# A change to a kernel

A Trainium2 kernel in raw Bass. Each change is traced through the code before it is run; then its result is given, and at the end why.

## The inputs

From the reference program:

~~~python
kernel_name = 'mk_adaln_d1_jaxref_r8_268de6'
~~~

The reference program's inputs, by name, type and shape:

~~~text
L0_attn_x: float32 [4, 512, 128]
L0_attn_norm_w: float32 [128]
L0_attn_in_w: float32 [512, 128]
L0_attn_in_b: float32 [512]
L0_attn_dwa_k: float32 [256, 1, 4]
L0_attn_dwa_b: float32 [256]
L0_attn_A: float32 [256, 16]
L0_attn_Bm: float32 [16, 256]
L0_attn_sym_k: float32 [256, 1, 9]
L0_attn_sym_b: float32 [256]
L0_attn_pw_w: float32 [256, 256]
L0_attn_pw_b: float32 [256]
L0_attn_ha_w: float32 [128, 256]
L0_attn_ha_b: float32 [128]
L0_attn_hb_w: float32 [128, 256]
L0_attn_hb_b: float32 [128]
L0_attn_fuse_w: float32 [256, 256]
L0_attn_fuse_b: float32 [256]
L0_attn_out_w: float32 [128, 256]
L0_attn_out_b: float32 [128]
L0_ffn_router_w: float32 [160, 128]
L0_ffn_expert_bias: float32 [160]
L0_ffn_w_gate: float32 [160, 64, 128]
L0_ffn_w_down: float32 [160, 128, 64]
L0_ffn_w_gate_shared: float32 [64, 128]
L0_ffn_w_down_shared: float32 [128, 64]
L0_c: float32 [4, 128]
L0_wmod: float32 [128, 768]
~~~

## The kernel

This version passes the check below. Parts that the changes do not touch are left out, as marked.

~~~python
from contextlib import ExitStack
import concourse.bass as bass
from concourse import mybir
F32 = mybir.dt.float32
F16 = mybir.dt.float16
ALU = mybir.AluOpType
ACT = mybir.ActivationFunctionType
AX = mybir.AxisListType
P = 128
B, L, D = 4, 512, 128
DI = 2 * D
ML = DI // P
DS, DC = 16, 4
KS = 9
PADL = KS // 2
NT = L // P
E, TOPK, INTER = 160, 8, 64
ROUTED_SCALE = 2.5
PAIRS = E // 2
WS = 16.0
ES = 64.0
CS = 16.0
YS = CS * ES
DUOS = PAIRS // 2
ALL = B * DUOS
HOLD = 2
LAG = 4
SRING = 4
GRING = 3
CRING = 4
AHEAD = 3
WCOLS = 1024
# ... lines 33 to 38 stand in the diff
V = {}
_at = 0
for _n, _w in (("norm_w", 1), ("in_b", 4), ("dwa_b", ML), ("sym_b", ML), ("pw_b", ML),
               ("ha_b", 1), ("hb_b", 1), ("dwa_k", ML * DC), ("sym_k", ML * KS), ("A", ML * DS), ("BmT", ML * DS),
               ("cT", B)):
    V[_n] = (_at, _w)
    _at += _w
NV = _at
M = {}
# ... lines 48 to 51 left out
    _at += _w
NM = _at
C = {}
_at = 0
for _n, _w in (("id", P), ("ones2", P), ("isym", L)):
# ... lines 57 to 82 stand in the diff
    att(0, "square")
    setup(3)
    att(0, "rms")
    setup(4)
    att(0, "hi")
    att(0, "low")
# ... lines 89 to 117 stand in the diff
    att(0, "ya1")
    setup(8)
    att(1, "square")
    att(1, "rms")
    att(0, "yb0")
    att(0, "yb1")
    att(0, "gy0")
    att(0, "gy1")
    att(1, "hi")
    att(1, "low")
    att(0, "o0")
    att(0, "o1")
    att(1, "turn")
    att(0, "x2")
# ... lines 132 to 158 stand in the diff
    att(0, "sum")
    att(1, "silu0")
    att(0, "cT")
# ... lines 162 to 181 stand in the diff
        duo(ALL + d)
    end(B - 1)
def build(nc, x, vecs, mats, wmod_d, outT_d, consts, rows, frow_d, symT, rsgT, sdT, idf_c, w_d, out):
    rowd = nc.dram_tensor("rows_mod", (1, (B - 1) * MODC), F32, kind="Internal").ap()
    cd = nc.dram_tensor("combine", (B, E, L), F32, kind="Internal").ap()
    with ExitStack() as ctx:
# ... lines 188 to 191 left out
        bank = [ctx.enter_context(nc.psum_tensor(f"bank{i}", [P, 512], F32)) for i in range(8)]
        TB, A1, A2, A3, A4, U0, U1, Y = bank
        TBh = TB[:].bitcast(F16)
        U = (U0, U1)
        w32 = sb("w32", [P, (PIECES + SHIFT) * WCOLS])
# ... lines 197 to 199 left out
        idf = sb("idf", [P, P])
# ... lines 201 to 205 left out
        wc_h, wc_l = sb("wc_h", [P, KS * DI], F16), sb("wc_l", [P, KS * DI], F16)
# ... lines 207 to 214 left out
        wo = sb("wo", [P, ML, D])
# ... lines 216 to 220 left out
        inb2, nws = sb("inb2", [P, ML]), sb("nws", [P, 1])
# ... lines 222 to 224 left out
        res = sb("res", [P, B * NT, D])
        t1, h = sb("t1", [P, NT, D]), sb("h", [P, NT, D])
        h0 = sb("h0", [P, NT, D])
        hr_h, hr_l = sb("hr_h", [P, NT, D], F16), sb("hr_l", [P, NT, D], F16)
        hnT = sb("hnT", [P, 2, L + 2 * PADL], F16)
        attw = sb("attw", [P, KS * DI])
        s32 = attw[:, 0:1024].rearrange("p (m l) -> p m l", m=ML)
        gate = attw[:, 1024:2048].rearrange("p (m l) -> p m l", m=ML)
# ... lines 233 to 236 left out
        pr, key, cw = (sb(n, [P, NT, E]) for n in ("pr", "key", "cw"))
# ... lines 238 to 242 left out
        ve, rstd, nb, mhalf, eps5 = (sb(n, [P, B * NT]) for n in ("ve", "rstd", "nb", "mhalf", "eps5"))
        ms, mse, rms, ve2, rstd2, nb2, eps6 = (sb(n, [P, NT]) for n in ("ms", "mse", "rms", "ve2", "rstd2", "nb2", "eps6"))
# ... lines 245 to 266 left out
        def v(name, i=0, n=1):
            at = V[name][0] + i
            return vec[:, at:at + n]
        def m(name, i=0, n=None):
            at, w = M[name]
            return mat[:, at + i:at + (w if n is None else i + n)]
        def k(name, rows=P):
            at, w = C[name]
# ... lines 275 to 286 left out
        ld_w = [sem(f"ld_w{i}") for i in range(PIECES)]
# ... lines 288 to 293 left out
        def modr(c, j, n=NT):
            return mod[:, c:c + 1, j * D:(j + 1) * D].broadcast_to([P, n, D])
        def staged(i):
            return w32[:, (i + SHIFT) * WCOLS:(i + SHIFT + 1) * WCOLS]
        def high(i, at=0, n=WCOLS):
            return w16[:, i * 2 * WCOLS + at:i * 2 * WCOLS + at + n]
        def low(i, at=0, n=WCOLS):
            return w16[:, (i * 2 + 1) * WCOLS + at:(i * 2 + 1) * WCOLS + at + n]
        def pair(J, q, kind):
# ... lines 303 to 310 stand in the diff
        @block.sync
        def _(sp):
            sp.dma_start(vec[:], vecs).then_inc(s["ld_vec"], 16)
            xv = x.rearrange("b (n p) d -> b p n d", p=P)
            def load_chunk(c):
                sp.dma_start(res[:, c * NT:(c + 1) * NT], xv[c]).then_inc(s[f"x_in{c}"], 16)
            load_chunk(0)
            sp.dma_start(wmod, wmod_d).then_inc(s["ld_wmod"], 16)
            sp.dma_start(mat[:, 0:NM], mats).then_inc(s["ld_mat"], 16)
            sp.dma_start(symr, symT.broadcast_to([P, KS * DI])).then_inc(s["ld_sym"], 16)
            sp.dma_start(idf[:], idf_c).then_inc(s["ld_idf"], 16)
            sp.dma_start(cst[:], consts).then_inc(s["ld_cst"], 16)
            sp.dma_start(outT[:], outT_d.rearrange("p (m d) -> p m d", m=ML)).then_inc(s["ld_outT"], 16)
            sp.dma_start(brow[:], rows.broadcast_to([P, E + D])).then_inc(s["ld_rows"], 16)
            sp.dma_start(frow, frow_d).then_inc(s["ld_frow"], 16)
            for c in range(1, B):
# ... lines 327 to 341 stand in the diff
                    sp.wait_ge(s["c_out"], 32 * (c + 1))
                if J >= CRING:
                    sp.wait_ge(s["gm"], J - CRING + 1)
                else:
                    sp.wait_ge(s["fold3"], 1)
                    sp.wait_ge(s["fold2"], 1)
                    sp.wait_ge(s["wb_ps"], 1)
                of = cd[c, 4 * d:4 * d + 4, :].rearrange("(h q) t -> h (q t)", h=2).rearrange("(o h) k -> o h k", o=1)
                sp.dma_start(cr[J % CRING], of.broadcast_to([INTER, 2, 2 * L]))\
                    .then_inc(ld_c[J % CRING], 16)
            def att(c, n):
                if n == "zmv":
                    if c:
                        sp.wait_ge(s["y_ps"], 2 * c)
                    else:
                        sp.wait_ge(s["zs_zero"], 1)
                        sp.wait_ge(s["zs_one"], 1)
                    sp.wait_ge(s["zh_set"], c + 1)
                    sp.wait_ge(s["zl_set"], c + 1)
                    for q in range(DC):
                        w = slice(32 * q, 32 * q + DS)
                        sp.dma_start(zs[w], zp[w, :, q:q + L]).then_inc(s["z_mv"], 16)
                elif n == "c_out":
                    sp.wait_ge(s["cT_set"], 2 * c + 1)
                    sp.dma_start(cd[c, 0:P, :], cT0[:]).then_inc(s["c_out"], 16)
                    sp.wait_ge(s["cT_set"], 2 * c + 2)
                    sp.dma_start(cd[c, P:E, :], cT1[:]).then_inc(s["c_out"], 16)
            def duo(J):
                if J == 0:
                    for i in range(AHEAD):
                        load(i)
                if J + AHEAD < ALL:
                    load(J + AHEAD)
# ... lines 375 to 381 stand in the diff
            g = nc.gpsimd
            g.memset(hnT[:, :, 0:PADL], 0.0).then_inc(s["pads"], 1)
            g.memset(hnT[:, :, PADL + L:], 0.0).then_inc(s["pads"], 1)
            g.memset(mhalf[:], -0.5).then_inc(s["eps_set"], 1)
            g.memset(eps5[:], 1e-5).then_inc(s["eps_set"], 1)
            g.memset(eps6[:], 1e-6).then_inc(s["eps_set"], 1)
            pool.wait_ge(s["eps_set"], 3)
            def setup(n):
                if n == 1:
                    pool.wait_ge(s["pool_zero"], 1)
                    g.memset(onec[:, DS:DS + 1], 1.0).then_inc(s["one_set"], 1)
                    pool.wait_ge(s["ld_vec"], 16)
                    for mm in range(ML):
                        for q in range(DC):
                            g.tensor_copy(bm4[:, mm, 32 * q:32 * q + DS], v("BmT", mm * DS, DS))
                        for q in (0, 32):
                            g.tensor_scalar(scol[:, mm, q:q + KS], v("sym_k", mm * KS, KS), v("in_b", ML + mm), None,
                                            ALU.mult)
                            g.tensor_copy(scol[:, mm, q + KS:q + KS + 1], v("sym_b", mm))
                        last = g.tensor_copy(a1[:, mm, 32:32 + DS], v("A", mm * DS, DS))
                    last.then_inc(s["bm_set"], 1)
                elif n == 2:
                    g.memset(zp[:, :, 0:1], 0.0).then_inc(s["pads"], 1)
                    g.memset(zp[:, :, L + 1:], 0.0).then_inc(s["pads"], 1)
                    g.memset(zs[:], 0.0).then_inc(s["zs_zero"], 1)
                    pool.wait_ge(s["zs_zero"], 1)
                    g.memset(zs[0:32, 0], WS).then_inc(s["zs_one"], 1)
            def att(c, n):
                if n == "stat":
                    w = slice(c * NT, (B if c else 1) * NT)
                    pool.wait_ge(s["aggr"], c + 1)
                    g.tensor_tensor(ve[:, w], mv[:, w, 1], eps5[:, w], ALU.add).then_inc(s["ve_set"], 1)
                    pool.wait_ge(s["ve_set"], c + 1)
                    g.tensor_tensor(rstd[:, w], ve[:, w], mhalf[:, w], ALU.pow).then_inc(s["rstd_set"], 1)
                elif n == "rms":
                    pool.wait_ge(s["sq_set"], c + 1)
                    g.tensor_tensor(mse[:], ms[:], eps6[:], ALU.add).then_inc(s["mse_set"], 1)
                    pool.wait_ge(s["mse_set"], c + 1)
                    g.tensor_tensor(rms[:], mse[:], mhalf[:, 0:NT], ALU.pow).then_inc(s["rms_set"], 1)
                elif n == "rstd2":
                    pool.wait_ge(s["aggr2"], c + 1)
                    g.tensor_tensor(ve2[:], mv2[:, :, 1], eps5[:, 0:NT], ALU.add).then_inc(s["ve2_set"], 1)
                    pool.wait_ge(s["ve2_set"], c + 1)
                    g.tensor_tensor(rstd2[:], ve2[:], mhalf[:, 0:NT], ALU.pow).then_inc(s["rstd2_set"], 1)
            walk(setup, att, nothing, nothing, nothing)
        @block.scalar
        def _(act):
# ... lines 429 to 438 left out
            def setup(n):
                if n == 0:
                    act.wait_ge(s["ld_vec"], 16)
                    a(scb, v("cT", 0, B).rearrange("p (b o) -> p b o", o=1).broadcast_to([P, B, P]), ACT.Silu)\
                        .then_inc(s["scb_set"], 1)
                    act.wait_ge(s["pool_zero"], 1)
                    for mm in range(ML):
                        for q in range(DC):
                            last = a(ak[:, mm, 32 * q:32 * q + DS], v("A", mm * DS, DS), ACT.Identity,
                                     scale=v("dwa_k", mm * DC + q))
                    last.then_inc(s["ak_set"], 1)
                    rows_of(0)
                elif n == 2:
                    act.wait_ge(s["row_ps"], 1)
                    a(row4[:, 0:512], A1[0:B], ACT.Copy)
                    a(row4[:, 512:MODC], A2[0:B, 0:MODC - 512], ACT.Copy).then_inc(s["row_half"], 1)
                elif n == 4:
                    taps_hi(0)
                    taps_hi(1)
                elif n == 5:
                    taps_hi(2)
                    act.wait_ge(s["sc_ps"], 1)
                    a(rsym[0:32], A3[0:32, 0:DI], ACT.Copy, scale=ES)
                    a(tmp_h[32:64, 0], A3[32:64, 0:DI], ACT.Copy, scale=ES).then_inc(s["sc_hi"], 1)
                    act.wait_ge(s["winf_set"], 2)
                    a(win_h[:], winf[:, 0:DI], ACT.Copy).then_inc(s["win_hi"], 1)
                    act.wait_ge(s["nws_set"], 2)
                    act.wait_ge(s["fold2"], 1)
                    a(wz_h[:], A4[:, 0:P], ACT.Identity, scale=nws[:, 0:1]).then_inc(s["wz_hi"], 1)
                elif n == 7:
                    act.wait_ge(s["fold3"], 1)
                    a(waf_h[:], Y[:, 0:DI], ACT.Copy, scale=ES / WS).then_inc(s["waf_hi"], 1)
                    act.wait_ge(s["wb_ps"], 1)
                    a(wb[:].rearrange("p m o -> p (m o)"), TB[:], ACT.Copy, scale=ES).then_inc(s["wb_set"], 1)
                elif n == 8:
                    act.wait_ge(s["ld_rows"], 16)
                    a(rrtr[0:32], ebias[0:32], ACT.Copy, scale=ES)
                    a(tmp_h[32:64, 2, 0:E], ebias[32:64], ACT.Copy, scale=ES).then_inc(s["rr_set"], 1)
                    act.wait_ge(s["ld_rsg"], 16)
                    a(rsg_h[:], rsg[:], ACT.Copy, scale=ES).then_inc(s["rsg_hi"], 1)
                    act.wait_ge(s["ld_sd"], 16)
                    a(sdw[:], sdf[:], ACT.Copy, scale=YS).then_inc(s["sdw_set"], 1)
            def piece(i0, i1):
                for i in range(i0, i1):
                    act.wait_ge(ld_w[i], 16)
                    if i >= SHIFT:
# ... lines 485 to 498 stand in the diff
                    if c:
                        act.wait_ge(s["hnT_ps"], c)
                    for t in range(NT):
                        last = a(hr_h[:, t, :], h[:, t, :], ACT.Square, scale=D ** -0.5, accum_out=ms[:, t:t + 1])
                    last.then_inc(s["sq_set"], 1)
                elif n == "hi":
                    act.wait_ge(s["rms_set"], c + 1)
                    for t in range(NT):
                        a(hr_h[:, t, :], h[:, t, :], ACT.Identity, scale=rms[:, t:t + 1]).then_inc(s["hr_hi"], 1)
                elif n == "zh":
# ... lines 509 to 514 left out
                    a(zp[:, 0, 1:L + 1], A4[:], ACT.Identity, bias=zb[:, 0:1]).then_inc(s["zh_set"], 1)
                elif n == "hnT":
# ... lines 517 to 520 left out
                    a(hnT[:, :, PADL:PADL + L], TBh.rearrange("p (a l) -> p a l", a=2), ACT.Copy)\
                        .then_inc(s["hnT_set"], 1)
                elif n in ("silu0", "silu1"):
                    q = int(n[4])
                    if c:
# ... lines 526 to 545 stand in the diff
                elif n == "xh":
                    b = c % 2
                    act.wait_ge(s["h2T_ps"], c + 1)
                    if c >= 2:
                        act.wait_ge(s["up_ps"], 2 * DUOS * (c - 1))
                    a(x_h[b][:], TB[:], ACT.Copy).then_inc(s["xh_set"], 1)
                elif n == "prob":
                    if c:
                        act.wait_ge(s["cw_set"], c)
                    for q in range(2):
                        act.wait_ge(s["lg_ps"], 2 * c + q + 1)
                        a(pr[:, 2 * q:2 * q + 2, :], (A4, A3)[q][:, 0:2 * E].rearrange("p (n e) -> p n e", n=2),
                          ACT.Sigmoid, scale=1.0 / ES).then_inc(s["pr_set"], 1)
                elif n == "ss":
# ... lines 560 to 562 left out
                    a(ss32[:], TB[0:INTER, :], ACT.Silu, scale=1.0 / ES).then_inc(s["ss_set"], 1)
                elif n == "cT_sb":
                    if c:
                        act.wait_ge(s["c_out"], 32 * c)
                    act.wait_ge(s["cT_ps"], 2 * c + 1)
                    a(cT0[:], A4[:], ACT.Copy).then_inc(s["cT_set"], 1)
                    act.wait_ge(s["cT_ps"], 2 * c + 2)
                    a(cT1[:], A3[0:E - P, :], ACT.Copy).then_inc(s["cT_set"], 1)
            def duo(J):
                def silu(q):
                    act.wait_ge(s["up_ps"], 2 * J + q + 1)
                    a(sr[J % SRING][:, q * L:(q + 1) * L], U[q][:], ACT.Silu, scale=1.0 / ES).then_inc(s["s_done"], 1)
                if J < ALL:
                    if J >= SRING:
                        act.wait_ge(s["lo_set"], J - SRING + 1)
# ... lines 578 to 586 stand in the diff
                    if n >= GRING:
                        act.wait_ge(s["dn_ps"], n - GRING + 1)
                    elif n == 0:
                        act.wait_ge(s["row_ps"], 1)
                        act.wait_ge(s["rr_set"], 2)
# ... lines 592 to 594 left out
            def evict(c):
                act.wait_ge(s["dn_ps"], (c + 1) * DUOS)
                act.wait_ge(s["gb_set"], 4)
                if c:
                    act.wait_ge(s["yT_ps"], c)
                a(yT[:], Y[:], ACT.Identity, scale=gbc[:, c:c + 1]).then_inc(s["y_set"], 1)
            def end(c):
# ... lines 602 to 605 left out
        def _(dve):
            e = nc.vector
            def gains(rw, mag, sgn, done):
                e.tensor_scalar(rw[:, 1, :], rw[:, 1, :], 1.0, None, ALU.add).then_inc(done, 1)
                e.tensor_scalar(rw[:, 4, :], rw[:, 4, :], 1.0, None, ALU.add).then_inc(done, 1)
                e.tensor_scalar(sgn, rw[:, 2, :], 0.0, 2.0, ALU.is_ge, ALU.mult).then_inc(done, 1)
                dve.wait_ge(done, 3)
                e.scalar_tensor_tensor(out=mag, in0=sgn, scalar=-1.0, in1=rw[:, 2, :], op0=ALU.add, op1=ALU.mult)\
                    .then_inc(done, 1)
                dve.wait_ge(done, 4)
                e.tensor_scalar(mag, mag, 0.25, None, ALU.max).then_inc(done, 1)
                dve.wait_ge(done, 5)
                e.scalar_tensor_tensor(out=rw[:, 2, :], in0=sgn, scalar=-1.0, in1=mag, op0=ALU.add, op1=ALU.mult)\
                    .then_inc(done, 1)
            def taps(q):
                return slice(q * KS * DI // SYMQ, (q + 1) * KS * DI // SYMQ)
            def sym(q):
                w = symr[:, taps(q)].rearrange("p (t o) -> p t o", o=DI)
                e.tensor_tensor(w, w, over(winf[:, DI:], KS // SYMQ), ALU.mult).then_inc(s["sym_set"], 1)
# ... lines 625 to 628 left out
            def setup(n):
# ... lines 630 to 685 left out
            def gates():
                dve.wait_ge(s["gb_ps"], 1)
                e.tensor_scalar(gbs[:], TB[:, 0:B], 0.0, 2.0, ALU.is_ge, ALU.mult).then_inc(s["gb_set"], 1)
# ... lines 689 to 692 left out
                e.tensor_scalar(gbm[:], gbm[:], 0.25, 1.0 / YS, ALU.max, ALU.mult).then_inc(s["gb_set"], 1)
# ... lines 694 to 701 left out
            def att(c, n):
                tiles = slice(c * NT, c * NT + NT)
                xc = res[:, tiles, :]
                if n == "stat":
                    all_ = range(c, B if c else 1)
                    w = slice(c * NT, (all_[-1] + 1) * NT)
                    for i in all_:
                        dve.wait_ge(s[f"x_in{i}"], 16)
                        for t in range(i * NT, i * NT + NT):
                            last = e.bn_stats(st[:, t, :], res[:, t, :])
# ... lines 712 to 715 left out
                    last.then_inc(s["aggr"], 1)
                elif n == "nb":
                    w = slice(c * NT, (B if c else 1) * NT)
                    dve.wait_ge(s["rstd_set"], c + 1)
                    e.scalar_tensor_tensor(out=nb[:, w], in0=mv[:, w, 0], scalar=-1.0, in1=rstd[:, w], op0=ALU.mult,
# ... lines 721 to 741 stand in the diff
                    e.tensor_tensor(xc, t1[:], xc, ALU.add).then_inc(s["gx_set"], 1)
                    dve.wait_ge(s["gx_set"], c + 1)
                    dve.wait_ge(s["gob_set"], c + 1)
                    e.tensor_tensor(xc, over(gob[:], NT), xc, ALU.add).then_inc(s["base_set"], 1)
                elif n == "low":
                    if c:
                        dve.wait_ge(s["hnT_ps"], c)
                    for t in range(NT):
                        dve.wait_ge(s["hr_hi"], c * NT + t + 1)
                        last = e.scalar_tensor_tensor(out=hr_l[:, t, :], in0=h[:, t, :], scalar=rms[:, t:t + 1],
                                                      in1=hr_h[:, t, :], op0=ALU.mult, op1=ALU.subtract)
                    last.then_inc(s["hr_lo"], 1)
                elif n == "wo":
# ... lines 755 to 758 left out
                    e.scalar_tensor_tensor(out=wo[:], in0=outT[:], scalar=0.5 / ES, in1=modr(c, 2, ML),
                                           op0=ALU.mult, op1=ALU.mult).then_inc(s["wo_set"], 1)
                    dve.wait_ge(s["ld_rows"], 16)
                    if c:
                        dve.wait_ge(s["base_set"], c)
                    e.tensor_tensor(gob[:], outb, mod[:, c, 2 * D:3 * D], ALU.mult).then_inc(s["gob_set"], 1)
                elif n == "zl":
# ... lines 766 to 768 left out
                    e.scalar_tensor_tensor(out=zp[:, 1, 1:L + 1], in0=A4[:], scalar=zb[:, 0:1], in1=zp[:, 0, 1:L + 1],
                                           op0=ALU.add, op1=ALU.subtract).then_inc(s["zl_set"], 1)
                elif n in ("gy0", "gy1"):
                    q = int(n[2])
                    dve.wait_ge(s["gate_set"], c * ML + q + 1)
                    dve.wait_ge(s["y_ps"], c * ML + q + 1)
                    e.scalar_tensor_tensor(out=gate[:, q, :], in0=gate[:, q, :], scalar=1.0, in1=(A1, A2)[q][:],
                                           op0=ALU.add, op1=ALU.mult).then_inc(s["gy_set"], 1)
                elif n == "x2":
                    dve.wait_ge(s["o_ps"], 2 * c + 2)
                    dve.wait_ge(s["base_set"], c + 1)
                    e.tensor_tensor(xc, A3[:].rearrange("p (n d) -> p n d", d=D), xc, ALU.add).then_inc(s["x2_set"], 1)
                elif n == "bn":
                    dve.wait_ge(s["x2_set"], c + 1)
                    for t in range(NT):
                        last = e.bn_stats(st2[:, t, :], res[:, c * NT + t, :])
                    last.then_inc(s["stats2"], 1)
                    dve.wait_ge(s["stats2"], c + 1)
# ... lines 787 to 809 stand in the diff
                    if c >= 2:
                        dve.wait_ge(s["up_ps"], 2 * DUOS * (c - 1))
                    e.tensor_tensor(x_l[b][:], TB[:], x_h[b][:], ALU.subtract).then_inc(s["xl_set"], 1)
                elif n == "max":
                    if c == 0:
# ... lines 815 to 819 left out
                elif n == "swap":
# ... lines 821 to 824 left out
                elif n == "cw":
# ... lines 826 to 830 left out
                    e.tensor_reduce(sm[:], mx[:], AX.X, ALU.add).then_inc(s["sm_set"], 1)
                elif n == "sum":
                    dve.wait_ge(s["sm_set"], c + 1)
                    e.tensor_scalar(sme[:], sm[:], 1e-9, 1.0 / (ROUTED_SCALE * CS), ALU.add, ALU.mult).then_inc(s["sme_set"], 1)
# ... lines 835 to 838 left out
                    e.tensor_tensor(cw[:], cw[:], bc(rs[:], E), ALU.mult).then_inc(s["cn_set"], 1)
            def duo(J):
# ... lines 841 to 848 left out
            def end(c):
# ... lines 850 to 859 left out
        def _(pe):
            mm = nc.tensor.matmul
            turn = nc.tensor.transpose
            def split(dst, lhs, rhs, start=True, stop=True):
                (lh, ll), (rh, rl) = lhs, rhs
                mm(dst, lh, rh, start=start, stop=False)
                mm(dst, ll, rh, start=False, stop=False)
                return mm(dst, lh, rl, start=False, stop=stop)
# ... lines 868 to 870 left out
            def setup(n):
                if n == 0:
                    pe.wait_ge(s["ld_wmod"], 16)
                    pe.wait_ge(s["scb_set"], 1)
                    rows_of(0)
                    mm(TB[:, 0:B], wmod[:, MODC:], scb[:, :, 0]).then_inc(s["gb_ps"], 1)
                    mm(A1[0:B, :], scb[:, :, 0], wmod[:, 0:512])
                    mm(A2[0:B, 0:MODC - 512], scb[:, :, 0], wmod[:, 512:MODC]).then_inc(s["row_ps"], 1)
                elif n == 2:
                    pe.wait_ge(s["ld_mat"], 16)
                    pe.wait_ge(s["bm_set"], 1)
                    for q in range(ML):
                        mm(Y[:, 0:P], m("haT", q * P, P), bm4[:, q, :], start=(q == 0), stop=(q == ML - 1))
                    for q in range(ML):
                        mm(Y[:, P:P + DI], m("hbT", q * P, P), m("pw", q * DI, DI), start=(q == 0), stop=(q == ML - 1))
                    for q in range(ML):
                        last = mm(Y[:, 384:385], m("hbT", q * P, P), v("pw_b", q), start=(q == 0), stop=(q == ML - 1))
                    last.then_inc(s["fold1"], 1)
                    pe.wait_ge(s["ak_set"], 1)
                    for q in range(ML):
                        mm(A4[:, 0:P], m("inv", q * D, D), ak[:, q, :], start=(q == 0), stop=(q == ML - 1))
                    for q in range(ML):
                        mm(A4[:, P:P + 1], ak[:, q, :], v("in_b", ML + q), start=(q == 0), stop=False)
                    for q in range(ML):
                        last = mm(A4[:, P:P + 1], a1[:, q, :], v("dwa_b", q), start=False, stop=(q == ML - 1))
                    last.then_inc(s["fold2"], 1)
                    pe.wait_ge(s["ld_idf"], 16)
                    for q in range(ML):
                        last = turn(A3[0:64, q * P:(q + 1) * P], scol[:, q, :], idf[:])
                    last.then_inc(s["sc_ps"], 1)
                elif n == 6:
                    pe.wait_ge(s["fold1_sb"], 1)
                    pe.wait_ge(s["one_set"], 1)
                    pe.wait_ge(s["ld_frow"], 16)
                    mm(Y[:, 0:DI], gmat, m("fuseT", 0, DI), start=True, stop=False)
                    mm(Y[:, 0:DI], byc, m("fuseT", 0, DI), start=False, stop=False)
                    mm(Y[:, 0:DI], jbc, m("fuseT", DI, DI), start=False, stop=False)
                    mm(Y[:, 0:DI], onec, frow, start=False, stop=True).then_inc(s["fold3"], 1)
                    pe.wait_ge(s["hnT_set"], 1)
                    for q in range(ML):
                        last = mm(TB[:, q * DI:(q + 1) * DI], qmat[:, q * P:(q + 1) * P], m("fuseT", DI, DI))
                    last.then_inc(s["wb_ps"], 1)
            def taps(q, k0, i0, i1, w_h, w_l, bk, start, ready):
                for i in range(i0, i1):
                    if ready and i % (KS // SYMQ) == 0:
                        pe.wait_ge(s["wc_lo"], i // (KS // SYMQ) + 1)
                    w = slice(i * DI + q * P, i * DI + (q + 1) * P)
                    split(bk[:], (w_h[:, w], w_l[:, w]),
                          (hnT[:, 0, i + k0:i + k0 + L], hnT[:, 1, i + k0:i + k0 + L]),
                          start=start and i == i0, stop=False)
            def att(c, n):
                if n == "turn":
                    pe.wait_ge(s["ld_cst"], 16)
                    pe.wait_ge(s["hr_lo"], c + 1)
                    if c == 0:
# ... lines 926 to 953 stand in the diff
                    split(A4[:], (wz_h[:], wz_l[:]), (hnT[:, 0, PADL:PADL + L], hnT[:, 1, PADL:PADL + L])).then_inc(s["z_ps"], 1)
                elif n == "gate":
                    if c:
                        pe.wait_ge(s["cT_set"], 2 * c)
                    else:
                        pe.wait_ge(s["win_lo"], 1)
                    pe.wait_ge(s["zl_set"], c + 1)
                    for q in range(ML):
                        w = slice(q * P, (q + 1) * P)
                        split((A3, A4)[q][:], (win_h[:, w], win_l[:, w]),
                              (hnT[:, 0, PADL:PADL + L], hnT[:, 1, PADL:PADL + L])).then_inc(s["gate_ps"], 1)
                elif n in ("ya0", "ya1"):
# ... lines 966 to 981 left out
                elif n in ("o0", "o1"):
                    if n == "o0":
                        pe.wait_ge(s["gy_set"], c * ML + ML)
                        pe.wait_ge(s["wo_set"], c + 1)
                    for t in (0, 1) if n == "o0" else (2, 3):
                        w = slice(t * P, (t + 1) * P)
                        for i in range(ML):
# ... lines 989 to 1004 stand in the diff
                        pe.wait_ge(s["rr_set"], 2)
                        pe.wait_ge(s["rsg_lo"], 1)
                    pe.wait_ge(s["xl_set"], c + 1)
                    pe.wait_ge(s["gate_set"], c * ML + ML)
                    pe.wait_ge(s["zl_set"], 2 if c == 0 else c + 1)
                    for t in range(NT):
# ... lines 1011 to 1013 left out
                        dst = (A4, A3)[t // 2][:, t % 2 * E:(t % 2 + 1) * E]
                        mm(dst, k("ones2", 64), rrtr[:], start=True, stop=False)
                        b = c % 2
                        last = split(dst, (x_h[b][:, w], x_l[b][:, w]), (rsg_h[:, 0:E], rsg_l[:, 0:E]), start=False)
                        if t % 2:
                            last.then_inc(s["lg_ps"], 1)
                elif n == "shup":
                    pe.wait_ge(s["xl_set"], c + 1)
                    b = c % 2
                    split(TB[0:INTER, :], (rsg_h[:, E:], rsg_l[:, E:]), (x_h[b][:], x_l[b][:])).then_inc(s["sh_ps"], 1)
# ... lines 1024 to 1032 left out
            def duo(J):
# ... lines 1034 to 1037 left out
                if J < ALL and J % DUOS == 0:
                    pe.wait_ge(s["xl_set"], J // DUOS + 1)
                for q in range(2):
                    if J < ALL:
# ... lines 1042 to 1046 left out
                        split(U[q][:], pair(J, q, 0), (x_h[b][:], x_l[b][:])).then_inc(s["up_ps"], 1)
                    if n >= 0 and d == 0 and q == 0:
# ... lines 1049 to 1053 left out
                        pe.wait_ge(s["ss_set"], c + 1)
                        mm(Y[:], sdw[:], ss32[:], start=True, stop=False).then_inc(s["sd_ps"], 1)
                    if n >= 0:
                        if q == 0:
                            pe.wait_ge(s["lo_set"], n + 1)
                            if c == 0 and d % (PER // 2) == 0:
                                pe.wait_ge(s["w_lo"], 2 * (d // (PER // 2)) + 2)
                        w_ = slice(q * L, (q + 1) * L)
                        last = split(Y[:], pair(n, q, 1), (gh[n % GRING][:, w_], gl[n % GRING][:, w_]), start=False,
                                     stop=(d == DUOS - 1 and q == 1))
                        if q:
# ... lines 1065 to 1074 stand in the diff
                    last = turn(TB[:, t * P:(t + 1) * P], yT[:, t * P:(t + 1) * P], idf[:])
                last.then_inc(s["yT_ps"], 1)
            walk(setup, att, nothing, duo, end)
_W = "L0_attn_"
_F = "L0_ffn_"
def kernel(**inputs):
# ... lines 1081 to 1083 left out
    a = {n: np.asarray(t) for n, t in inputs.items()}
    def blocks(t):
        return np.concatenate(np.split(t.reshape(t.shape[0], -1), t.shape[0] // P), 1)
    w = {n[len(_W):]: t for n, t in a.items() if n.startswith(_W)}
    f = {n[len(_F):]: t for n, t in a.items() if n.startswith(_F)}
# ... lines 1089 to 1122 left out
~~~

## The check

Each version is built for the chip and then run in the instruction-level simulator with its race detector on. The run must end, and the outputs must be finite and agree with the reference within bounds. A version can fail by a data race, a semaphore race, a deadlock, NaN or inf, wrong values, a read of memory that it has not written, or a refusal by the build. The simulator fills memory that was never written with NaN and refuses most reads of bytes that still belong to an earlier tile. The race detector takes semaphore waits and drains, with what follows from them, as order. Queue order serves between TensorE's matmuls and transposes, except in the row-tile case below; on another engine it does not order a compute instruction's write after an earlier compute instruction's read, whatever the distance. It also counts as data races, when nothing orders them, two engines on one PSUM bank and 32-partition quadrant, reads included; two matmuls from different row tiles of one tiling mode into one bank and quadrant; and two Pool instructions in which different Q7 cores both read or both write the same 16 partitions, the cores being counted from each operand's start partition. A wait on an engine's compute instruction covers its earlier compute instructions. Most reads of SBUF or PSUM bytes last written under another tensor's name are refused, padding included.

## Change 1, to the kernel above

~~~diff
--- before.py
+++ after.py
@@ -33,6 +33,7 @@
 PIECES = 2 * PAIRS * P // WCOLS
 PER = WCOLS // P
 SHIFT = 2
+EARLY = 8
 SYMQ = 3
 SPLIT = 6
 MODC = 5 * D
@@ -57,26 +58,28 @@
     C[_n] = (_at, _w)
     _at += _w
 NCST = _at
-FIRST = {
-    0: ("ya0", "silu1"), 1: ("ya1",), 2: ("gate",), 3: ("tanh", "yb0"), 4: ("yb1", "gy0"), 5: ("gy1", "wo"),
-    6: ("base0",), 7: ("o0", "base1"), 8: ("o1",), 9: ("x2",), 10: ("bn",),
-    11: ("rstd2",), 12: ("t2",), 13: ("h2m",), 14: ("h2a",), 16: ("turn2",), 17: ("table", "xh"), 18: ("xl",),
-    20: ("logit", "shup"), 21: ("prob", "ss"), 22: ("max",), 23: ("swap", "cw"), 24: ("sum",), 26: ("cT",), 27: ("cT_sb",), 28: ("c_out",),
+REST = {
+    0: ("z",), 1: ("zh",), 2: ("zl",), 3: ("zmv", "wo"), 4: ("gate", "base0"), 5: ("ya0", "tanh0", "base1"), 6: ("ya1", "tanh1"),
+    7: ("yb0",), 8: ("yb1", "gy0"), 9: ("gy1",), 11: ("o0",), 12: ("o1",), 13: ("x2",), 14: ("bn",), 15: ("rstd2",), 16: ("nb2",),
+    17: ("t2a",), 18: ("t2b",), 19: ("h2m",), 20: ("h2a",), 22: ("turn2",), 23: ("xh",), 24: ("xl",), 26: ("logit", "shup"),
+    27: ("prob",), 28: ("ss",), 29: ("max",), 30: ("swap",), 31: ("cw",), 32: ("sum",), 34: ("cT",), 35: ("cT_sb", "c_out"),
 }
-LATER = {
-    0: ("turn",), 1: ("hnT",), 2: ("z", "conv0a"), 3: ("zh", "conv0b"), 4: ("zl", "conv0c"), 5: ("zmv", "conv1a", "silu0"),
-    6: ("conv1b",), 7: ("conv1c",), 8: ("gate", "silu1"), 9: ("ya0", "tanh"), 10: ("ya1", "wo"), 11: ("yb0",),
-    12: ("yb1", "gy0"), 13: ("gy1", "base0"), 14: ("base1",), 15: ("o0",), 16: ("o1",), 17: ("x2",), 18: ("bn",),
-    19: ("rstd2",), 20: ("t2",), 21: ("h2m",), 22: ("h2a",), 24: ("turn2",), 25: ("table", "xh"), 26: ("xl",), 28: ("logit", "shup"),
-    29: ("prob", "ss"), 30: ("max",), 31: ("swap", "cw"), 32: ("sum",), 34: ("cT",), 35: ("cT_sb", "c_out"),
+FRONT = {
+    7: ("t1a",), 8: ("t1b",), 10: ("hm",), 11: ("ha",), 12: ("square",), 13: ("rms",), 15: ("hi",), 16: ("low",), 18: ("turn",),
+    19: ("hnT",), 30: ("silu0",), 37: ("silu1",),
 }
-NORM = {31: ("t1",), 32: ("hm",), 33: ("ha",), 34: ("square",), 35: ("rms",), 36: ("hi",), 37: ("low",)}
+TAPS = {20: 1, 21: 1, 22: 1, 23: 1, 24: 1, 25: 1, 27: 2, 28: 2, 29: 1, 30: 1, 31: 1, 32: 1, 33: 1, 35: 1, 36: 1}
+PIECE_AT = [round(1 + 2.6 * i) for i in range(PIECES - 6)]
+def front(d):
+    done = sum(n for at, n in TAPS.items() if at < d)
+    return FRONT.get(d, ()) + tuple(f"conv{i // KS}:{i % KS}:{i % KS + 1}" for i in range(done, done + TAPS.get(d, 0)))
 def walk(setup, att, piece, duo, end):
     setup(0)
     att(0, "stat")
     att(0, "nb")
     setup(1)
-    att(0, "t1")
+    att(0, "t1a")
+    att(0, "t1b")
     att(0, "hm")
     att(0, "ha")
     setup(2)
@@ -89,29 +92,32 @@
     att(0, "turn")
     att(0, "hnT")
     setup(5)
-    att(0, "conv0a")
+    att(0, "conv0:0:3")
     setup(6)
     att(0, "z")
     att(0, "zh")
     att(0, "zl")
     att(0, "zmv")
-    att(0, "conv0b")
+    setup(20)
+    att(0, "conv0:3:6")
     setup(7)
-    att(0, "conv0c")
+    att(0, "conv0:6:9")
     att(0, "silu0")
     att(0, "wo")
     att(0, "base0")
     att(0, "base1")
     att(1, "stat")
-    att(0, "conv1a")
-    att(0, "conv1b")
-    att(0, "conv1c")
+    att(0, "conv1:0:3")
+    att(0, "conv1:3:6")
+    att(0, "conv1:6:9")
     att(1, "nb")
     piece(0, 3)
     att(0, "silu1")
     att(0, "gate")
-    att(0, "tanh")
-    att(1, "t1")
+    att(0, "tanh0")
+    att(0, "tanh1")
+    att(1, "t1a")
+    att(1, "t1b")
     att(1, "hm")
     att(1, "ha")
     att(0, "ya0")
@@ -132,27 +138,29 @@
     att(1, "hnT")
     att(0, "bn")
     att(0, "rstd2")
+    att(0, "nb2")
     att(1, "z")
-    att(1, "conv0a")
-    att(1, "conv0b")
-    att(0, "t2")
+    att(1, "conv0:0:3")
+    att(1, "conv0:3:6")
+    att(0, "t2a")
+    att(0, "t2b")
     att(0, "h2m")
     att(0, "h2a")
     att(1, "zh")
     att(1, "zl")
     att(1, "zmv")
     piece(3, 4)
-    att(1, "conv0c")
+    att(1, "conv0:6:9")
     att(0, "turn2")
     att(0, "table")
     att(0, "xh")
     att(0, "xl")
-    att(1, "conv1a")
+    att(1, "conv1:0:3")
     att(0, "logit")
     att(0, "shup")
     att(0, "prob")
     att(0, "ss")
-    att(1, "conv1b")
+    att(1, "conv1:3:6")
     att(0, "max")
     att(0, "swap")
     att(0, "cw")
@@ -162,20 +170,22 @@
     att(0, "cT_sb")
     att(0, "c_out")
     piece(4, 6)
-    att(1, "conv1c")
+    att(1, "conv1:6:9")
+    att(1, "silu1")
     ready = 6
     for c in range(B):
-        plan = {0: FIRST, B - 1: {}}.get(c, LATER)
         for d in range(DUOS):
             duo(c * DUOS + d)
             if d == LAG and c:
                 end(c - 1)
-            for n in plan.get(d, ()):
-                att(c + 1, n)
+            if c + 1 < B and not (c == 0 and d < 4 and d != 3):
+                for n in REST.get(d, ()):
+                    if c or n != "zmv":
+                        att(c + 1, n)
             if c + 2 < B:
-                for n in NORM.get(d, ()):
+                for n in front(d):
                     att(c + 2, n)
-            if c == 0 and d % 2 == 1 and ready < PIECES:
+            if c == 0 and d in PIECE_AT:
                 piece(ready, ready + 1)
                 ready += 1
     for d in range(LAG):
@@ -303,8 +313,6 @@
             u = (J % DUOS) * 2 + q
             i, at = 2 * (u // PER) + kind, u % PER * P
             return high(i, at, P), low(i, at, P)
-        def HB(c):
-            return h if c else h0
         def nothing(*_):
             return None
         block = ctx.enter_context(nc.Block())
@@ -327,15 +335,19 @@
                 load_chunk(c)
             sp.dma_start(rsg[:], rsgT).then_inc(s["ld_rsg"], 16)
             sp.dma_start(sdf[:], sdT).then_inc(s["ld_sd"], 16)
-            for i in range(PIECES):
-                if i == 12:
+            def weights(i0, i1):
+                for i in range(i0, i1):
+                    sp.dma_start(staged(i), w_d[:, i * WCOLS:(i + 1) * WCOLS]).then_inc(ld_w[i], 16)
+            weights(0, EARLY)
+            def setup(n):
+                if n == 20:
                     sp.wait_ge(s["row_set"], 6)
                     sp.dma_start(rowd.rearrange("o (b j) -> (o b) j", b=B - 1), row4[1:B]).then_inc(s["row_out"], 16)
-                elif i == PIECES - 3:
+                    weights(EARLY, EARLY + 2)
                     sp.wait_ge(s["row_out"], 16)
                     sp.dma_start(mod[:, 1:B].rearrange("p b j -> p (b j)"), rowd.broadcast_to([P, (B - 1) * MODC]))\
                         .then_inc(s["ld_mod"], 16)
-                sp.dma_start(staged(i), w_d[:, i * WCOLS:(i + 1) * WCOLS]).then_inc(ld_w[i], 16)
+                    weights(EARLY + 2, PIECES)
             def load(J):
                 c, d = divmod(J, DUOS)
                 if d == 0:
@@ -375,7 +387,7 @@
             def end(c):
                 sp.wait_ge(s["fin"], c + 1)
                 sp.dma_start(ov[c], res[:, c * NT:(c + 1) * NT]).then_inc(s["out_st"], 16)
-            walk(nothing, att, nothing, duo, end)
+            walk(setup, att, nothing, duo, end)
             sp.wait_ge(s["out_st"], 16 * B)
         @block.gpsimd
         def _(pool):
@@ -485,14 +497,14 @@
                         act.wait_ge(s["w_lo"], i - SHIFT + 1)
                     a(high(i), staged(i), ACT.Copy, scale=ES).then_inc(s["w_hi"], 1)
             def att(c, n):
-                if n == "t1":
+                if n in ("t1a", "t1b"):
                     act.wait_ge(s["nb_set"], 1 + (c > 0))
-                    act.wait_ge(s["base_set"], 1 if c == 1 else c)
-                    if c >= 2:
-                        act.wait_ge(s["hm_set"], 2 * c)
-                    for t in range(NT):
+                    if c:
+                        act.wait_ge(s["u_set"], c)
+                        act.wait_ge(s["hr_lo"], c)
+                    for t in (0, 1) if n == "t1a" else (2, 3):
                         w = slice(c * NT + t, c * NT + t + 1)
-                        last = a(t1[:, t, :], res[:, c * NT + t, :], ACT.Identity, bias=nb[:, w], scale=rstd[:, w])
+                        last = a(h[:, t, :], res[:, c * NT + t, :], ACT.Identity, bias=nb[:, w], scale=rstd[:, w])
                     last.then_inc(s["t1_set"], 1)
                 elif n == "square":
                     act.wait_ge(s["hn_set"], c + 1)
@@ -526,20 +538,20 @@
                         act.wait_ge(s["y_ps"], 2 * c)
                     act.wait_ge(s["conv_ps"], c * ML + q + 1)
                     a(s32[:, q, :], (A1, A2)[q][:], ACT.Silu, scale=1.0 / ES).then_inc(s["s_set"], 1)
-                elif n == "tanh":
+                elif n in ("tanh0", "tanh1"):
+                    q = int(n[4])
                     if c:
                         act.wait_ge(s["o_ps"], 2 * c)
-                    for q in range(ML):
-                        act.wait_ge(s["gate_ps"], c * ML + q + 1)
-                        a(gate[:, q, :], (A3, A4)[q][:], ACT.Tanh, bias=inb2[:, q:q + 1], scale=0.5 / ES)\
-                            .then_inc(s["gate_set"], 1)
-                elif n == "t2":
+                    act.wait_ge(s["gate_ps"], c * ML + q + 1)
+                    a(gate[:, q, :], (A3, A4)[q][:], ACT.Tanh, bias=inb2[:, q:q + 1], scale=0.5 / ES)\
+                        .then_inc(s["gate_set"], 1)
+                elif n in ("t2a", "t2b"):
                     act.wait_ge(s["nb2_set"], c + 1)
                     act.wait_ge(s["base_set"], c + 1)
-                    if c == 0:
-                        act.wait_ge(s["h_set"], 2)
-                    for t in range(NT):
-                        a(t1[:, t, :], res[:, c * NT + t, :], ACT.Identity, bias=nb2[:, t:t + 1],
+                    if c:
+                        act.wait_ge(s["h2T_ps"], c)
+                    for t in (0, 1) if n == "t2a" else (2, 3):
+                        a(h0[:, t, :], res[:, c * NT + t, :], ACT.Identity, bias=nb2[:, t:t + 1],
                           scale=rstd2[:, t:t + 1]).then_inc(s["t2_set"], 1)
                 elif n == "table":
                     a(dum[:], v("cT"), ACT.Sigmoid).then_inc(s["table_set"], 1)
@@ -578,9 +590,9 @@
                     elif J == 0:
                         act.wait_ge(s["wb_ps"], 1)
                         act.wait_ge(s["win_lo"], 1)
+                    if J >= DUOS and J % DUOS == LAG:
+                        evict(J // DUOS - 1)
                     silu(0)
-                if J >= DUOS and J % DUOS == LAG:
-                    evict(J // DUOS - 1)
                 n = J - HOLD
                 if 0 <= n < ALL:
                     act.wait_ge(s["gm"], n + 1)
@@ -721,21 +733,14 @@
                                            op1=ALU.mult).then_inc(s["nb_set"], 1)
                 elif n == "hm":
                     mod_ready(c)
-                    dve.wait_ge(s["t1_set"], c + 1)
-                    if c == 1:
-                        dve.wait_ge(s["hr_lo"], 1)
-                        dve.wait_ge(s["hr_hi"], NT)
-                        dve.wait_ge(s["u_set"], 1)
-                    elif c:
-                        dve.wait_ge(s["h2T_ps"], c)
-                    e.tensor_tensor(h[:], t1[:], modr(c, 1), ALU.mult).then_inc(s["h_set"], 1)
+                    dve.wait_ge(s["t1_set"], 2 * c + 2)
+                    e.tensor_tensor(h[:], h[:], modr(c, 1), ALU.mult).then_inc(s["h_set"], 1)
                 elif n == "ha":
                     dve.wait_ge(s["h_set"], c + 1)
                     e.tensor_tensor(h[:], h[:], modr(c, 0), ALU.add).then_inc(s["hn_set"], 1)
                 elif n == "base0":
                     dve.wait_ge(s["hn_set"], c + 1)
-                    if c == 1:
-                        dve.wait_ge(s["hm_set"], 2)
+                    dve.wait_ge(s["gx_set"], c)
                     e.tensor_tensor(t1[:], h[:], modr(c, 2), ALU.mult).then_inc(s["u_set"], 1)
                 elif n == "base1":
                     dve.wait_ge(s["u_set"], c + 1)
@@ -787,23 +792,20 @@
                     for t in range(NT):
                         last = e.bn_aggr(mv2[:, t, :], st2[:, t, :])
                     last.then_inc(s["aggr2"], 1)
-                elif n == "rstd2":
+                elif n == "nb2":
                     dve.wait_ge(s["rstd2_set"], c + 1)
                     e.scalar_tensor_tensor(out=nb2[:], in0=mv2[:, :, 0], scalar=-1.0, in1=rstd2[:], op0=ALU.mult,
                                            op1=ALU.mult).then_inc(s["nb2_set"], 1)
                 elif n == "h2m":
-                    if c == 0:
-                        dve.wait_ge(s["hr_lo"], 2)
-                        dve.wait_ge(s["hr_hi"], 2 * NT)
                     for i in range(2):
                         w = slice(2 * i, 2 * i + 2)
                         dve.wait_ge(s["t2_set"], c * NT + 2 * i + 2)
-                        e.tensor_tensor(HB(c)[:, w], t1[:, w], modr(c, 4, 2), ALU.mult).then_inc(s["hm_set"], 1)
+                        e.tensor_tensor(h0[:, w], h0[:, w], modr(c, 4, 2), ALU.mult).then_inc(s["hm_set"], 1)
                 elif n == "h2a":
                     for i in range(2):
                         w = slice(2 * i, 2 * i + 2)
                         dve.wait_ge(s["hm_set"], 2 * c + i + 1)
-                        e.tensor_tensor(HB(c)[:, w], HB(c)[:, w], modr(c, 3, 2), ALU.add).then_inc(s["h2_set"], 1)
+                        e.tensor_tensor(h0[:, w], h0[:, w], modr(c, 3, 2), ALU.add).then_inc(s["h2_set"], 1)
                 elif n == "xl":
                     b = c % 2
                     dve.wait_ge(s["xh_set"], c + 1)
@@ -926,28 +928,30 @@
                         pe.wait_ge(s["gb_set"], 2)
                     elif c == 1:
                         pe.wait_ge(s["wb_set"], 1)
+                    elif c == 2:
+                        pe.wait_ge(s["ss_set"], 1)
                     else:
-                        pe.wait_ge(s["ss_set"], c)
+                        pe.wait_ge(s["fin"], c - 2)
                     for a, t_ in enumerate((hr_h, hr_l)):
                         for t in range(NT):
                             last = turn(TBh[:, a * L + t * P:a * L + (t + 1) * P], t_[:, t, :], k("id"))
                     last.then_inc(s["hnT_ps"], 1)
                 elif n[0:4] == "conv":
-                    q, i = int(n[4]), "abc".index(n[5])
+                    q, i0, i1 = (int(i) for i in n[4:].split(":"))
                     bk = (A1, A2)[q]
-                    if i == 0:
+                    if i0 == 0:
                         pe.wait_ge(s["hnT_set"], c + 1)
                         if c:
                             pe.wait_ge(s["gy_set"], 2 * (c - 1) + q + 1)
-                    taps(q, 0, 3 * i, 3 * i + 3, wc_h, wc_l, bk, i == 0, c + q == 0)
-                    if i == 2:
+                    taps(q, 0, i0, i1, wc_h, wc_l, bk, i0 == 0, c + q == 0)
+                    if i1 == KS:
                         if c + q == 0:
                             pe.wait_ge(s["sc_lo"], 1)
                         mm(bk[:], rsym[:, q * P:(q + 1) * P], k("isym", 64), start=False, stop=True).then_inc(s["conv_ps"], 1)
                 elif n == "z":
                     pe.wait_ge(s["hnT_set"], c + 1)
                     if c:
-                        pe.wait_ge(s["cT_set" if c > 1 else "gate_set"], 2 * (c - 1) if c > 1 else 2)
+                        pe.wait_ge(s["cT_set" if c > 1 else "gate_set"], 2 * c)
                     else:
                         pe.wait_ge(s["wz_lo"], 1)
                         pe.wait_ge(s["zb_set"], 1)
@@ -989,16 +993,14 @@
                             last = mm(A3[:, w], gate[:, i, w], wo[:, i, :], start=(i == 0), stop=(i == ML - 1))
                     last.then_inc(s["o_ps"], 1)
                 elif n == "turn2":
-                    if c == 0:
-                        pe.wait_ge(s["hnT_set"], 2)
-                    elif c == 1:
-                        pe.wait_ge(s["ss_set"], 1)
+                    if c + 1 < B:
+                        pe.wait_ge(s["hnT_set"], c + 2)
                     else:
                         pe.wait_ge(s["fin"], c - 1)
                     for t in range(NT):
                         if t % 2 == 0:
                             pe.wait_ge(s["h2_set"], 2 * c + t // 2 + 1)
-                        last = turn(TB[:, t * P:(t + 1) * P], HB(c)[:, t, :], idf[:])
+                        last = turn(TB[:, t * P:(t + 1) * P], h0[:, t, :], idf[:])
                     last.then_inc(s["h2T_ps"], 1)
                 elif n == "logit":
                     if c == 0:
@@ -1065,10 +1067,8 @@
                             last.then_inc(s["dn_ps"], 1)
             def end(c):
                 pe.wait_ge(s["y_set"], c + 1)
-                if c + 2 < B:
-                    pe.wait_ge(s["hnT_set"], c + 3)
-                elif c + 2 == B:
-                    pe.wait_ge(s["ss_set"], B)
+                if c + 1 < B:
+                    pe.wait_ge(s["ss_set"], c + 2)
                 else:
                     pe.wait_ge(s["fin"], c)
                 for t in range(NT):
~~~

### Trace

1. The hunks in order.
- Constants: `EARLY = 8` is added.
- `FIRST`, `LATER` and `NORM` become `REST`, `FRONT`, `TAPS` and `PIECE_AT`. `front(d)` generates conv names of one tap each.
- Prologue of `walk`: `t1`, `t2` and `tanh` are split, conv pieces are renamed by tap range, `nb2` and `setup(20)` are new, and `silu1` of chunk 1 moves here.
- Main loop: `REST` serves chunk c+1, `front` serves c+2, `PIECE_AT` serves the weight pieces.
- `HB` is removed, so the second norm always uses `h0`.
- SP: weight loads are cut into `weights(...)`, with the row round trip in `setup(20)`.
- ACT: `t1a/b` write `h` instead of `t1`; `tanh0/1` each cover one q; `t2a/b` write `h0`; `evict` moves under `if J < ALL`.
- DVE: `hm` works in place on `h`; `base0` waits `gx_set`; `nb2` is split from `rstd2`; `h2m` and `h2a` use `h0`.
- PE: `turn`, `conv`, `z`, `turn2` and `end` change waits on TB, A1, A2 and A4.

2. Constants first. `PAIRS` is 80, `DUOS` is 40, and `PIECES` = 2·80·128/1024 = 20. `PIECE_AT` has 14 entries: 1, 4, 6, 9, 11, 14, 17, 19, 22, 24, 27, 30, 32, 35. All are distinct and below 40, so pieces 6 to 19 are each issued once. Duo d uses pieces up to 2·(d//4)+1. At d=36 that is piece 19, converted after d=35; at d=32 it is piece 17, and 6+12 = 18 pieces are ready by then. At d=28, 17 are ready and 16 are needed. The schedule of pieces holds.

3. Chunk 1 under `REST`. With c=0, d=0, 1 and 2 are skipped and d=3 drops only `zmv`. The prologue carries `z`, `zh`, `zl` and `zmv` of chunk 1, plus all conv pieces, `silu0` and `silu1`. So `conv_ps` reaches 2 for chunk 0 and 4 for chunk 1, and `silu1` of chunk 1 waits 1·2+1+1 = 4. Chunk 1 is complete.

4. Now the generated conv pieces for chunks 2 and 3. Does `TAPS` cover `ML * KS` = 18 taps? The dictionary runs:
- 20 to 25, one each: running total 6.
- 27 with 2 (8), 28 with 2 (10).
- 29, 30, 31, 32, 33, one each: 15.
- 35 and 36, one each: 17.

There is no entry for 26, 34 or 37 onward. `front(d)` starts at `done`, the sum over earlier keys, and emits `range(done, done + TAPS.get(d, 0))`. Hand run: d=20 emits i=0, `conv0:0:1`. d=28 has done = 8 and emits i=8 and 9, `conv0:8:9` and `conv1:0:1`. d=33 has done = 14 and emits `conv1:5:6`. d=35 has done = 15 and emits `conv1:6:7`. d=36 has done = 16 and emits `conv1:7:8`. For d=37, 38 and 39 the range is empty. Index 17, `conv1:8:9`, is never produced.

5. What hangs on that missing tap? In PE's `conv` the closing part is `if i1 == KS:` followed by `mm(bk[:], rsym[...], k("isym", 64), start=False, stop=True).then_inc(s["conv_ps"], 1)`. For q=0, `conv0:8:9` has i1 = 9, so `conv_ps` becomes 5 for chunk 2. For q=1 the largest i1 is 8, so the closing matmul and its increment are not issued. Both the last tap and the `rsym` term are absent from A2.

6. The waiter: `FRONT` has `37: ("silu1",)`. On ACT this is `act.wait_ge(s["conv_ps"], c * ML + q + 1)`, which for c=2 and q=1 is 2·2+1+1 = 6. The increments ever reachable before it are 2 + 2 + 1 = 5. Could another producer raise `conv_ps`? Among the printed lines only the closing matmul increments it. Could chunk 3 supply the sixth? `conv0:8:9` of chunk 3 comes at c=1, d=28 in PE's stream. Before it, PE's conv0 start waits `hnT_set` >= 4, which ACT sets at c=1, d=19, after the `silu1` of chunk 2 in ACT's own stream. ACT's queue is in order, so it cannot get there. The cycle is closed: ACT waits for PE, and PE waits for ACT.

7. Does anything stop before c=0, d=37? The new prologue is checked for order. `t1a` of chunk 1 waits `u_set` 1, and `base0` of chunk 0 is earlier in `walk`; it waits `hr_lo` 1, also earlier. These cover the reads of `h` by `base0`, by `low`, and through `hr_hi` by ACT's `hi`. `hm` waits `t1_set` 2c+2, and the two halves add one each.

8. `t2a` writes `h0`: for c=0 there is no wait on a reader, and no printed `att` line reads `h0` before it. For c=1 it waits `h2T_ps` 1, the transposes that read `h0`. `h2m` waits `t2_set` per pair of tiles, 4 increments per chunk, which `t2a/b` give.

9. `base0` reuses `t1`; the earlier reader is `base1`, counted by `gx_set`, so `wait_ge(gx_set, c)` orders it. The next `base0` of chunk 1 sits at d=4, before `t1a` of chunk 2 at d=7, which waits `u_set` 2. That pair does not stall.

10. TB: `turn` of chunk 2 at d=18 waits `ss_set` 1, already issued for chunk 0. `turn2` of chunk 1 at d=22 waits `hnT_set` 3, from `hnT` of chunk 2 at d=19. The conv of chunk 2 at d=20 waits `gy_set` 3 for A1 and, at d=28, 4 for A2; `gy0` and `gy1` of chunk 1 are at d=8 and d=9. No stall there.

11. SP: `zmv` of chunk 0 precedes `setup(20)` and needs only `zs`, `zh_set` and `zl_set`. `weights(0, EARLY)` delivers pieces 0 to 7 beforehand; `setup(20)` issues the other 12, and piece 8 is first converted at d=6. `row_set` is raised on lines left out, so that wait is not settled here, though it is an unchanged value of 6.

12. Weighing. The reuse of `h`, `h0`, `t1` and TB closes at the printed waits. The certain fault is arithmetic: `TAPS` sums to 17 against 18 taps, so `conv1:8:9` never exists and `conv_ps` stops at 5 while ACT needs 6. Every schedule meets it in the first chunk's duo loop at d=37. ACT then never issues duo 38 onward, `out_st` cannot reach 16·B, and the run should stop as a deadlock before wrong values from the missing tap can reach an output.

Verdict before the run: it deadlocks (chance of passing: 2 in 100).

### Result

The version deadlocked.

~~~text
DeadlockException: Deadlock detected!
simulate(): machine quiescent with 37 timeline(s) still parked — deadlock:
  core 0 I-1096: parked on SemWait { wait: SyncWait { sync_type: semaphore, id: 182, ant_name: Some("conv_ps"), wait_mode: sem_ge_imm, wait_value: Some(6), wait_reg: None }, receive_overhead_ns: 8 }
  core 0 I-209: parked on SemWait { wait: SyncWait { sync_type: semaphore, id: 222, ant_name: Some("gm"), wait_mode: sem_ge_imm, wait_value: Some(39), wait_reg: None }, receive_overhead_ns: 0 }
  core 0 I-2721: parked on SemWait { wait: SyncWait { sync_type: semaphore, id: 223, ant_name: Some("hi_set"), wait_mode: sem_ge_imm, wait_value: Some(37), wait_reg: None }, receive_overhead_ns: 7 }
  core 0 I-4506: parked on SemWait { wait: SyncWait { sync_type: semaphore, id: 221, ant_name: Some("s_done"), wait_mode: sem_ge_imm, wait_value: Some(77), wait_reg: None }, receive_overhead_ns: 29 }
[cut]
~~~

## Trying a fix

Steps 4 to 6 found this fault: the message's `conv_ps` wait for 6 is their `silu1` of chunk 2, and `s_done` 77 is the `silu(0)` of duo 38 behind it. `TAPS` must total 18; the gap at 34 takes one tap without moving `conv0` past `silu0`.

~~~diff
--- before.py
+++ after.py
@@ -69,5 +69,5 @@
     19: ("hnT",), 30: ("silu0",), 37: ("silu1",),
 }
-TAPS = {20: 1, 21: 1, 22: 1, 23: 1, 24: 1, 25: 1, 27: 2, 28: 2, 29: 1, 30: 1, 31: 1, 32: 1, 33: 1, 35: 1, 36: 1}
+TAPS = {20: 1, 21: 1, 22: 1, 23: 1, 24: 1, 25: 1, 27: 2, 28: 2, 29: 1, 30: 1, 31: 1, 32: 1, 33: 1, 34: 1, 35: 1, 36: 1}
 PIECE_AT = [round(1 + 2.6 * i) for i in range(PIECES - 6)]
 def front(d):
~~~

Index 15 now comes at d=34, 16 at 35 and 17 at 36, so `conv1:8:9` issues the closing matmul and raises `conv_ps` to 6 before `silu1` at d=37; chunk 3 gets 8 likewise. The new tap waits on nothing more, since only `i0 == 0` waits. The remaining risk is a race or stall after duo 37, which the deadlock hid, likely on left-out waits for `h0` or `hnT`. The printed reuses of TB, `h` and `t1` close. Chance of passing: 85 in 100.

The patched version passed the check.

The run confirms that the entry `34: 1` cures the fault, in the simulator and not on a chip: the last tap and the `rsym` term are computed. The spread of taps stays, and nothing of the change is given up. A second tap at 36 would also make 18. The forecast's "only `i0 == 0` waits" is too wide: `conv` also waits `wc_lo` and `sc_lo`, but for `c + q == 0` alone, so the new tap meets neither.

## Why change 1 failed

The rule is the code's own count: a chunk needs `ML * KS` taps, and for each q the piece that ends at `KS` also issues the closing matmul, which carries the semaphore increment. Before the change each conv name covered three fixed taps and the closing matmul stood under `if i == 2:`, so `LATER`, with `conv1c` at 7 and `silu1` at 8, could not lose it. A chip would hang too (not run): the Trainium skill's page on debugging hangs lists an unsatisfiable semaphore wait as a usual cause.

The trace in hindsight. The forecast was right, and steps 4 to 6 decided it. One detail of step 1 is false and does not touch the verdict: it lists `conv` among the PE items that change waits on A1 and A2, but the `hnT_set`, `gy_set` and `sc_lo` waits in `conv` are unchanged and only its tap ranges differ. The recount bears out steps 2 and 4. Step 11 left `row_set` open because its increments are on lines left out; the park at d=37 shows that the failing run got past that wait, since the pieces loaded after it were needed by then. The patched version also supports the closings in steps 7 to 10 for `h`, `h0`, `t1` and TB, within the simulator. The trace named no second fault, and the run showed none.

To carry over. Where a change spreads a fixed number of steps over a table of slots, add up the table and check that every step with a semaphore increment is emitted, at a place that its engine can reach without progress beyond the wait for that increment.
